# A change to a kernel

A Trainium2 kernel in raw Bass. Each change is traced through the code before it is run; then its result is given, and at the end why.

## The inputs

From the reference program:

~~~python
kernel_name = 'mk_sandwich_d1_jaxref_r4_b2c2d7'
_drawn_inputs = setup_inputs
def setup_inputs(seed: int=0):
    np.random.seed(seed)
    _w = jnp.asarray
    def _L0_attn_setup():
        import jax, jax.numpy as jnp
        import numpy as np
        import math
        B, T, D = (4, 1024, 512)
        H = 16
        HD = D // H
        L = 64
        K_TOP = 4
        key = jax.random.key(seed)
        ks = jax.random.split(key, 10)
        lim = 1.0 / math.sqrt(D)
        u = lambda k, shape: jax.random.uniform(k, shape, jnp.float32, -lim, lim)
        return {'hidden_states': jax.random.normal(ks[0], (B, T, D), jnp.float32), 'Wq': u(ks[1], (D, D)), 'bq': u(ks[2], (D,)), 'Wk': u(ks[3], (D, D)), 'bk': u(ks[4], (D,)), 'Wv': u(ks[5], (D, D)), 'bv': u(ks[6], (D,)), 'Wo': u(ks[7], (D, D)), 'bo': u(ks[8], (D,)), 'latent_keys': jax.random.normal(ks[9], (L, D), jnp.float32) * 0.1}
    _L0_attn_in = _L0_attn_setup()
    def _L0_ffn_setup():
        import jax, jax.numpy as jnp
        import numpy as np
        D_MODEL = 512
        D_EXPERT = 2048
        EPS = 1e-08
        def ternary_quant(w):
            scale = jnp.mean(jnp.abs(w)) + EPS
            q = jnp.clip(jnp.round(w / scale), -1.0, 1.0) * scale
            return w + jax.lax.stop_gradient(q - w)
        key = jax.random.key(seed)
        k_x, k_up, k_gate, k_down = jax.random.split(key, 4)
        std_in = 1.0 / np.sqrt(D_MODEL)
        std_exp = 1.0 / np.sqrt(D_EXPERT)
        return {'x': jax.random.normal(k_x, (4, 512, D_MODEL), dtype=jnp.float32), 'W_up': jax.random.normal(k_up, (D_EXPERT, D_MODEL), dtype=jnp.float32) * std_in, 'W_gate': jax.random.normal(k_gate, (D_EXPERT, D_MODEL), dtype=jnp.float32) * std_in, 'W_down': jax.random.normal(k_down, (D_MODEL, D_EXPERT), dtype=jnp.float32) * std_exp}
    _L0_ffn_in = _L0_ffn_setup()
    _d = {'L0_attn_hidden_states': _L0_attn_in['hidden_states'], 'L0_attn_Wq': _L0_attn_in['Wq'], 'L0_attn_bq': _L0_attn_in['bq'], 'L0_attn_Wk': _L0_attn_in['Wk'], 'L0_attn_bk': _L0_attn_in['bk'], 'L0_attn_Wv': _L0_attn_in['Wv'], 'L0_attn_bv': _L0_attn_in['bv'], 'L0_attn_Wo': _L0_attn_in['Wo'], 'L0_attn_bo': _L0_attn_in['bo'], 'L0_attn_latent_keys': _L0_attn_in['latent_keys'], 'L0_ffn_W_up': _L0_ffn_in['W_up'], 'L0_ffn_W_gate': _L0_ffn_in['W_gate'], 'L0_ffn_W_down': _L0_ffn_in['W_down']}
    _x0 = _d['L0_attn_hidden_states']
    _d['L0_attn_hidden_states'] = jax.random.normal(jax.random.fold_in(jax.random.key(seed), 1), (2, 2048, 512), dtype=_x0.dtype)
    del _x0
    return _d
def setup_inputs(seed=0):
    import zlib
    import numpy as np
    out = dict(_drawn_inputs(seed))
    spreads = {}
    factors = {'L0_attn_bq': 3.303}
    for name, (base, spread) in spreads.items():
        noise = np.random.default_rng([zlib.crc32(name.encode()), seed]).standard_normal(out[name].shape)
        drawn = base * np.exp(spread * noise) if base else spread * noise
        out[name] = jnp.asarray(drawn.astype(out[name].dtype))
    for name, factor in factors.items():
        out[name] = (out[name] * factor).astype(out[name].dtype)
    return out
~~~

## The kernel

This version passes the check below. Parts that the changes do not touch are left out, as marked.

~~~python
from contextlib import ExitStack
import concourse.bass as bass
from concourse import mybir
ALU = mybir.AluOpType
ACT = mybir.ActivationFunctionType
AX = mybir.AxisListType
F32 = mybir.dt.float32
F16 = mybir.dt.float16
U32 = mybir.dt.uint32
RMAX = bass.bass_isa.ReduceOp.max
RADD = bass.bass_isa.ReduceOp.add
P = 128
D = 512
KD = D // P
H = 16
HD = D // H
NL = 64
TOPK = 4
E = 2048
NE = E // P
TT = 4
CH = TT * P
PADS = 8 - TOPK
LW = NL + PADS
EPS = 1e-5
# ... lines 26 to 29 left out
WS = 2.0 ** 13
AS = 2.0 ** 5
PROJ = AS / (XS * WS)
# ... lines 33 to 69 stand in the diff
        def sb(name, shape, dt=F32):
            return ctx.enter_context(nc.sbuf_tensor(name, shape, dt))
        def sem(name):
            return ctx.enter_context(nc.semaphore(name))
        TU = sb("TU", [P, KD * E], F16)
        TG = sb("TG", [P, KD * E], F16)
        TD = sb("TD", [P, NE * D], F16)
        tu = TU[:, :].rearrange("p (k e) -> p k e", k=KD)
        tg = TG[:, :].rearrange("p (k e) -> p k e", k=KD)
        td = TD[:, :].rearrange("p (j d) -> p j d", j=NE)
        wT = [[sb(f"w{w}_{s}", [P, KD, D], F16) for s in ("hi", "lo")] for w in ("q", "v", "o")]
        latL = [sb(f"latL_{s}", [P, KD, 2 * NL], F16) for s in ("hi", "lo")]
        latV = [sb(f"latV_{s}", [P, H // 2, HD], F16) for s in ("hi", "lo")]
        bo_b = sb("bo_b", [P, D])
# ... lines 84 to 87 left out
        x1_kept = sb("x1_kept", [P, D])
        nby_kept = sb("nby_kept", [P, 1])
# ... lines 90 to 94 left out
        X1T = sb("X1T", [P, 2, KD, CH], F16)
# ... lines 96 to 109 left out
        mvf = sb("mvf", [P, 2, 2])
# ... lines 111 to 113 left out
        vaf = sb("vaf", [P, 2])
# ... lines 115 to 118 left out
        rcf = sb("rcf", [P, 2])
        nb1 = sb("nb1", [P, TT])
        nbx = sb("nbx", [P, 2])
        nby, nby_last = sb("nby", [P, TT]), sb("nby_last", [P, TT])
        nbf = sb("nbf", [P, 2])
# ... lines 124 to 142 left out
        tota = sb("tota", [P, 3])
        sw = sb("sw", [P, 3])
        hw = sb("hw", [P, 3])
# ... lines 146 to 151 stand in the diff
        def csem(name, n):
            PER[name] = n
            return sem(name)
        x_in_loaded = csem("x_in_loaded", 16)
        x_res_loaded = [sem(f"x_res_loaded{t}") for t in range(TT)]
        out_stored = [sem(f"out_stored{t}") for t in range(TT)]
        ln1_stats, ln1_mean, ln1_var, ln1_rstd, ln1_bias = (sem(f"ln1_{n}") for n in ("stats", "mean", "var", "rstd", "bias"))
        xn1_ready = sem("xn1_ready")
        x_hi, x_lo, x_t = sem("x_hi"), sem("x_lo"), [sem(f"x_t{s}") for s in range(2)]
        q_done, q32_ready, q_hi, q_lo = sem("q_done"), sem("q32_ready"), sem("q_hi"), sem("q_lo")
        v_read = sem("v_read")
        kept, nby_saved = sem("kept"), sem("nby_saved")
# ... lines 164 to 173 left out
        ln2_stats, ln2_mean, ln2_var, ln2_rstd, ln2_bias = (sem(f"ln2_{n}") for n in ("stats", "mean", "var", "rstd", "bias"))
        xn2_ready = sem("xn2_ready")
        x1_hi, x1_lo, x1_t = sem("x1_hi"), sem("x1_lo"), [sem(f"x1_t{s}") for s in range(2)]
        ug_done, tanh_ready, t1_ready, h32_ready = sem("ug_done"), sem("tanh_ready"), sem("t1_ready"), sem("h32_ready")
# ... lines 178 to 184 stand in the diff
        own_wait_pe = sem("own_wait_pe")
        aw_loaded = [sem(f"aw_loaded{n}") for n in range(7)]
        w_loaded = [sem(f"w_loaded{n}") for n in range(24)]
# ... lines 188 to 191 left out
        asum_done, tot_ready, tota_ready, tern_step = (sem(n) for n in ("asum_done", "tot_ready", "tota_ready", "tern_step"))
# ... lines 193 to 196 left out
        FREED = {"Q": (q32_ready, KD), "L": (l_ready, 8),
                 "DN": (f_sum, TT), "WT": (wt_lo, 3 * KD), "VW": (a32_ready, KD), "WO": (y_ready, TT)}
        def wait(eng, s, c, per, n):
            v = c * per + max(n, 0)
            if not isinstance(v, int) or v > 0:
                eng.wait_ge(s, v)
# ... lines 203 to 217 left out
        ASUM_DVE = (0, 1, 2, 3)
# ... lines 219 to 225 left out
        out_buf = [Lr[:, :, :].rearrange("p h l -> p (h l)")[:, D * s:D * s + D] for s in range(2)]
        def residual(is_last):
            return x_in if is_last else x1
        def split_buffers(kind, c, t):
            if kind == "first" and c == 0:
                return (qaT[t // 2][:, :, :].rearrange("p k t -> p (k t)").bitcast(F32)[:, (t % 2) * D:(t % 2 + 1) * D],
                        PT[:, 0, 2 * t:2 * t + 2, :].rearrange("p k t -> p (k t)"))
            if kind == "first" and c == 1:
                return xn[:, :], X1T[:, t // 2, 2 * (t % 2):2 * (t % 2) + 2, :].rearrange("p k t -> p (k t)")
            return xn[:, :], halves[:, t % 2, :]
# ... lines 236 to 249 left out
        WSCALE = (0, 2, 3)
        block = ctx.enter_context(nc.Block())
        @block.sync
        def _(sp):
# ... lines 254 to 271 left out
            sp.dma_start(raw_a[1].rearrange("p (m d) -> p m d", m=KD), Wv.rearrange("(m p) d -> p m d", p=P)).then_inc(aw_loaded[1], 16)
            sp.dma_start(raw_a[2].rearrange("p (m d) -> p m d", m=KD), Wo.rearrange("(m p) d -> p m d", p=P)).then_inc(aw_loaded[2], 16)
            load_ffn(1, Wg, *range(8))
            sp.dma_start(bo_b[:, :], bo.rearrange("(a d) -> a d", a=1).broadcast_to([P, D])).then_inc(aw_loaded[6], 16)
            def body(i, kind, att, ffn, nxt):
                def s1(t):
                    wait(sp, x_lo, i + 1, TT, t + 1)
                    sp.sem_inc(own_wait_sp, 1)
                    wait(sp, v_read, i, 1, 1)
                    sp.sem_inc(own_wait_sp, 1)
                    transpose_rows(XT, t, split_buffers(kind, 1, t)[1], x_t)
                def t2(c, t):
                    wait(sp, x1_lo, i + c, TT, t + 1)
                    sp.sem_inc(own_wait_sp, 1)
                    wait(sp, ug_done, i + c, NE, 0)
                    sp.sem_inc(own_wait_sp, 1)
                    if kind == "first" and t == 0:
                        for s in range(2):
                            sp.wait_ge(x_t[s], 64)
                    transpose_rows(X1T, t, halves[:, t % 2, :], x1_t)
                def pt(t):
                    wait(sp, p_lo, i, TT, t + 1)
                    sp.sem_inc(own_wait_sp, 1)
                    wait(sp, vw_done, i, KD, 0)
                    sp.sem_inc(own_wait_sp, 1)
                    sp.dma_start_transpose(PT[:, :, :, t * P:(t + 1) * P].rearrange("p s k t -> p (s k) t"),
                                           halves[:, :, :].rearrange("p s d -> p (s d)")).then_inc(p_t, 16)
                def out(t):
                    wait(sp, out_ready, i - 1, TT, t + 1)
                    sp.dma_start(chunk(ov, i - 1)[:, t, :], out_buf[t % 2]).then_inc(out_stored[t], 16)
                def reload(t):
# ... lines 303 to 309 stand in the diff
                    sp.wait_ge(tern_ready, q + 1)
                    sp.dma_start(stages[2][q], Wd.rearrange("(a p) (b e) -> a b p e", p=P, b=2)[q // 2, q % 2]).then_inc(w_loaded[16 + q], 16)
                if nxt:
                    wait(sp, xn1_ready, i, TT, TT)
                    sp.dma_start(x_in[:, :, :], chunk(xv, i + 1)).then_inc(x_in_loaded, 16)
                if kind == "first":
# ... lines 316 to 321 left out
                    sp.wait_ge(tp_done, 16)
                    for t in range(TT):
                        sp.dma_start(x1[:, t, :], xv[0, :, t, :]).then_inc(x_res_loaded[t], 16)
# ... lines 325 to 351 left out
        def _(pe):
            def body(i, kind, att, ffn, nxt):
                plan = plans[kind]
                j = i - 1
                def bank_of(what, c, n):
                    bank, before = plan[(what, c, n)]
# ... lines 358 to 362 left out
                def weights(w):
                    pe.wait_ge(aw_loaded[w], 16)
                    for m in range(KD):
                        bank = bank_of("WT", 0, KD * w + m)
# ... lines 367 to 395 left out
                def q(m):
                    bank = bank_of("Q", 0, m)
# ... lines 398 to 403 left out
                def logits(*tiles):
                    banks = {(t, b): ring[:, bank_of("L", 0, 2 * t + b), :].rearrange("p (a s q l) -> p a s q l", a=2, s=2, q=2)
                             for t in tiles for b in range(2)}
                    if kind == "first" and 0 in tiles:
                        pe.wait_ge(lat_lo, 1)
                    for g in range(KD):
                        if 0 in tiles:
                            wait(pe, q_lo, i, KD, g + 1)
                        for t in tiles:
                            for n, (a, c) in enumerate(((0, 0), (0, 1), (1, 0))):
                                for b in range(2):
                                    rows = slice(64 * b, 64 * b + 64)
                                    last = pe.matmul(banks[t, b][:, g // 2, :, g % 2, :], qaT[a][rows, g, t * P:(t + 1) * P],
                                                     latL[c][rows, g, :].rearrange("p (s l) -> p s l", s=2),
                                                     start=(n == 0), stop=(n == 2))
                                    if g == KD - 1 and n == 2:
                                        last.then_inc(l_done, 1)
                def v(m):
                    if m == 0 and kind == "first":
                        pe.wait_ge(wt_lo, 3 * KD)
                    last = project(1, bank_of("VW", 0, m), m, False)
                    if m == KD - 1:
                        last.then_inc(v_read, 1)
                def weigh(a):
# ... lines 428 to 433 left out
                    for n, (b, c) in enumerate(((0, 0), (0, 1), (1, 0))):
                        for r in range(4):
                            for s in range(2):
                                rows = slice(64 * s, 64 * s + 64)
                                last = pe.matmul(ring[32 * r:32 * r + 32, banks[s], :], latV[b][rows, 4 * a + r, :],
                                                 PT[rows, c, 4 * a + r, :], start=False, stop=(n == 2), skip_group_check=True)
                                if n == 2 and r == 3:
                                    last.then_inc(vw_done, 1)
                def wo(t):
                    bank = bank_of("WO", 0, t)
                    n = 0
                    for k in range(KD):
                        if t == 0:
                            wait(pe, a_lo, i, KD, k + 1)
                        for a, b in ((0, 0), (0, 1), (1, 0)):
                            n += 1
# ... lines 450 to 466 stand in the diff
                        if t == 0:
                            wait(pe, h_lo, j, NE, e + 1)
                        for a in range(2):
                            last = pe.matmul(ring[:, bank, :], hT[:, a, e, t * P:(t + 1) * P], td[:, e, :],
                                             start=(e == 0 and a == 0), stop=(e == NE - 1 and a == 1))
                    last.then_inc(dn_done, 1)
                if kind == "first":
# ... lines 474 to 476 left out
                if att:
                    for m in range(KD):
                        q(m)
                if kind == "first":
                    ternary(0)
                    ternary(1)
                if kind == "first":
                    logits(0, 1)
                    weights(1)
                    after = {3: [(weights, 2)], 5: [(logits, 2)], 8: [(logits, 3)], 15: [(v, 0)],
                             17: [(v, 1)], 19: [(v, 2)], 21: [(v, 3), (weigh, 0), (weigh, 1)],
                             23: [(wo, 0), (wo, 1), (wo, 2), (wo, 3)]}
                    for n in range(24):
                        if n >= 2:
                            ternary(n)
# ... lines 492 to 518 stand in the diff
            def body(i, kind, att, ffn, nxt):
                plan = plans[kind]
                j = i - 1
                def blocks(what, c, n):
                    return ring[:, plan[(what, c, n)][0], :].rearrange("p (k b) -> p k b", k=KD)
                def s1_rows(c, t):
                    wait(act, ln1_bias, i + c, 1, 1)
                    if kind == "first" and c == 0:
                        pass
                    elif t:
                        wait(act, x_lo, i + c, TT, t)
                    elif kind != "first":
                        wait(act, x1_lo, i - 1, TT, TT)
                    rows, half = split_buffers(kind, c, t)
                    act.activation(rows, x_in[:, t, :], ACT.Identity, scale=rs1[:, t:t + 1],
                                   bias=nb1[:, t:t + 1]).then_inc(xn1_ready, 1)
# ... lines 535 to 542 left out
                    act.activation(half[:, 0:D], rows, ACT.Copy).then_inc(x_hi, 1)
                def t2_rows(c, t):
                    wait(act, ln2_bias, i + c, TT, t + 1)
                    if t:
                        wait(act, x1_lo, i + c, TT, t)
                    elif nxt:
                        wait(act, x_lo, i + 1, TT, TT)
                    else:
                        wait(act, x1_lo, i - 1, TT, TT)
                    act.activation(xn[:, :], residual(kind == "last" and c == 0)[:, t, :], ACT.Identity, scale=rsx[:, t % 2:t % 2 + 1],
                                   bias=nbx[:, t % 2:t % 2 + 1]).then_inc(xn2_ready, 1)
                    wait(act, xn2_ready, i + c, TT, t + 1)
                    if t >= 2:
                        wait(act, x1_t[t % 2], i + c, 32, 16)
                    elif kind == "mid":
                        wait(act, x_t[t % 2], i + 1, 32, 32)
                    else:
                        wait(act, p_t, i, 16 * TT, 16 * TT)
                    act.activation(halves[:, t % 2, 0:D], xn[:, :], ACT.Copy).then_inc(x1_hi, 1)
                def weights_hi(w):
                    if w < 2:
                        act.wait_ge(scales, w + 1)
                    for m in range(KD):
                        act.wait_ge(wt_done, KD * w + m + 1)
                        act.activation(wT[w][0][:, :, m * P:(m + 1) * P], blocks("WT", 0, KD * w + m), ACT.Copy,
                                       scale=up[:, WSCALE[w]:WSCALE[w] + 1]).then_inc(wt_hi, 1)
                def latL_hi():
                    act.wait_ge(lat_done, 1)
                    act.wait_ge(zeroed, 1)
                    for hh in range(4):
                        rows = slice(HD * hh, HD * hh + HD)
                        last = act.activation(latL[0][rows, :, (hh % 2) * NL:(hh % 2 + 1) * NL],
                                              ug[rows, 0, 0:KD * NL].rearrange("p (g l) -> p g l", g=KD), ACT.Copy,
                                              scale=up[rows, 1:2])
                    last.then_inc(lat_hi, 1)
                def latV_hi():
                    for hh in range(2):
                        rows = slice(NL * hh, NL * hh + NL)
# ... lines 581 to 584 left out
                def abs_sum(*pieces):
                    for n in pieces:
                        act.wait_ge(w_loaded[n], 16)
                        before = n - len(ASUM_DVE)
# ... lines 589 to 606 left out
                def q(m):
# ... lines 608 to 612 left out
                    act.activation(p32[:, m % 2, :], ring[:, plan[("Q", 0, m)][0], :], ACT.Identity,
                                   scale=PROJ, bias=bqs[:, m:m + 1]).then_inc(q32_ready, 1)
# ... lines 615 to 617 left out
                def logits(*tiles):
                    for t in tiles:
                        for b in range(2):
                            wait(act, l_done, i, 8, 2 * t + b + 1)
                            if b == 0:
                                wait(act, p_ready, i, TT, t - 1)
                            act.activation(Lb[:, t % 2, :, :].rearrange("p (a b c) l -> p a b c l", a=2, b=2)[:, :, b, :, 0:NL],
                                           ring[:, plan[("L", 0, 2 * t + b)][0], :].rearrange("p (a c l) -> p a c l", a=2, c=4),
                                           ACT.Copy, scale=clo[:, 0:1]).then_inc(l_ready, 1)
# ... lines 627 to 632 left out
                def probs_hi(t):
# ... lines 634 to 636 left out
                    for s in range(2):
                        if t == 0 and ffn:
                            wait(act, x1_t[s], i - 1, 32, 32)
                    act.activation(halves[:, 0, :], Pb, ACT.Copy, scale=PS).then_inc(p_hi, 1)
                def vw(m):
# ... lines 642 to 646 left out
                    act.activation(p32[:, m % 2, :], ring[:, plan[("VW", 0, m)][0], :], ACT.Identity,
                                   scale=PROJ, bias=bvs[:, m:m + 1]).then_inc(a32_ready, 1)
# ... lines 649 to 651 left out
                def keep_residual():
                    wait(act, x1_ready, i, TT, 0)
                    wait(act, f_sum, j, TT, 0)
                    act.activation(x1_kept[:, :], x1[:, TT - 1, :], ACT.Copy).then_inc(kept, 1)
                def tanh(e):
                    wait(act, ug_done, j, NE, e + 1)
                    wait(act, h32_ready, j, NE, e - 1)
                    act.activation(ugt[:, e % 2, :], ug[:, 2 * (e % 2), :], ACT.Tanh, scale=cu[:, 0:1]).then_inc(tanh_ready, 1)
                def hidden_hi(e):
                    wait(act, h32_ready, j, NE, e + 1)
# ... lines 662 to 670 stand in the diff
                    weights_hi(0)
                    latL_hi()
                    abs_sum(4, 5, 6, 7)
# ... lines 674 to 679 stand in the diff
                    evict_ternary(1)
                    weights_hi(1)
                    after = {0: [(exp4, 0), (abs_sum, 8)], 1: [(exps, 0), (abs_sum, 9, 10)], 2: [(abs_sum, 11, 12)],
                             3: [(abs_sum, 13, 14)], 4: [(abs_sum, 15), (weights_hi, 2), (latV_hi,)], 5: [(probs_hi, 0), (exp4, 1)], 6: [(logits, 2), (exps, 1)],
# ... lines 684 to 690 stand in the diff
                        if n + 1 + AHEAD in BELOW_ACT:
                            sign(n + 1 + AHEAD)
                        for f, *a in after.get(n, ()):
                            f(*a)
                    return
                for e in range(NE):
                    if ffn:
                        tanh(e)
                        if e:
# ... lines 700 to 706 stand in the diff
                    if e in (3, 6, 11, 15):
                        exp4((3, 6, 11, 15).index(e))
                    if e in (5, 9, 13):
                        exps((5, 9, 13).index(e))
                    if e == 7:
                        probs_hi(0)
                        logits(2)
                    if e == 11:
                        probs_hi(1)
                        logits(3)
                    if e == 15:
                        probs_hi(2)
                if ffn:
                    hidden_hi(NE - 1)
                if att:
# ... lines 722 to 749 stand in the diff
            pool.memset(id32[:, :], 0.0).then_inc(id_zeroed, 1)
            pool.memset(nh[:, :], -0.5).then_inc(consts, 1)
            pool.wait_ge(id_zeroed, 1)
# ... lines 753 to 778 left out
            def body(i, kind, att, ffn, nxt):
                j = i - 1
                def low_q(m):
                    wait(pool, q_hi, i, KD, m + 1)
                    pool.tensor_tensor(qaT[1][:, m, :], p32[:, m % 2, :], qaT[0][:, m, :], ALU.subtract).then_inc(q_lo, 1)
                def low_a(m):
                    wait(pool, a_hi, i, KD, m + 1)
                    pool.tensor_tensor(qaT[1][:, m, :], p32[:, m % 2, :], qaT[0][:, m, :], ALU.subtract).then_inc(a_lo, 1)
                def shift(t):
                    wait(pool, replaced, i, TT, t + 1)
                    buf = Lb[:, t % 2, :, 0:NL]
                    pool.tensor_tensor(buf, buf, v8[:, t % 2, :, 0:1].broadcast_to([P, H, NL]), ALU.subtract).then_inc(shifted, 1)
                def normalise(t):
# ... lines 792 to 794 left out
                    pool.tensor_tensor(Pb.rearrange("p (h l) -> p h l", h=H), Lb[:, t % 2, :, 0:NL],
                                       r4[:, t % 2, :].rearrange("p (h a) -> p h a", a=1).broadcast_to([P, H, NL]),
                                       ALU.mult).then_inc(p_ready, 1)
                def hidden_lo(e):
                    wait(pool, h_hi, j, NE, e + 1)
                    pool.tensor_tensor(hT[:, 1, e, :], ugt[:, 2 + e % 2, :], hT[:, 0, e, :], ALU.subtract).then_inc(h_lo, 1)
                def rstd_y(t):
# ... lines 802 to 807 stand in the diff
                    all_sum(0)
                if att:
                    for m in range(KD):
                        low_q(m)
                        if kind == "first" and m == 2:
                            all_maxima(1)
                if kind == "first":
                    after = {0: [(shift, 0)], 3: [(normalise, 0)], 5: [(all_sum, 1), (shift, 1)], 7: [(normalise, 1)],
                             8: [(shift, 2)], 10: [(normalise, 2)], 12: [(shift, 3), (normalise, 3), (all_sum, 2), (ln1_rstd_of, i + 1)],
                             23: [(low_a, 0), (low_a, 1), (low_a, 2), (low_a, 3), (rstd_y, 0), (rstd_y, 1),
                                  (rstd_x, 0, 0), (rstd_x, 0, 1), (rstd_y, 2), (rstd_y, 3), (rstd_x, 0, 2), (rstd_x, 0, 3)]}
                    for n in range(24):
                        if n + 1 + AHEAD < 24:
                            below(n + 1 + AHEAD)
                        for f, *a in after.get(n, ()):
                            f(*a)
                    return
                for e in range(NE):
                    if ffn:
                        hidden_lo(e)
                    if not att:
                        continue
                    if e in (2, 6, 10, 14):
                        shift((2, 6, 10, 14).index(e))
                    if e in (4, 8, 12):
                        normalise((4, 8, 12).index(e))
                if nxt:
                    ln1_rstd_of(i + 1)
                if att:
# ... lines 837 to 848 stand in the diff
                    rstd_x(0, 0)
# ... lines 850 to 861 stand in the diff
            def maxima(src, s, v, col):
                dve.wait_ge(aw_loaded[s], v)
                dve.tensor_reduce(mx[:, col:col + 1], src, AX.X, ALU.max, apply_absolute_value=True).then_inc(mx_ready, 1)
            def powers(g):
                cols, one = slice(2 * g, 2 * g + 2), slice(g, g + 1)
                at = 6 * g
                dve.wait_ge(ma_ready, g + 1)
                dve.tensor_scalar(sc[:, cols], ma[:, cols], TINY, None, ALU.max).then_inc(sc_step, 1)
                dve.wait_ge(sc_step, at + 1)
                dve.tensor_scalar(sc[:, cols].bitcast(U32), sc[:, cols].bitcast(U32), 0x7F800000, None,
                                  ALU.bitwise_and).then_inc(sc_step, 1)
                dve.wait_ge(sc_step, at + 2)
                dve.reciprocal(inv[:, cols], sc[:, cols]).then_inc(sc_step, 1)
                dve.tensor_tensor(clo[:, one], sc[:, 2 * g:2 * g + 1], sc[:, 2 * g + 1:2 * g + 2], ALU.mult).then_inc(sc_step, 1)
                dve.wait_ge(sc_step, at + 4)
                dve.tensor_scalar(up[:, cols], inv[:, cols], WS, None, ALU.mult)
                dve.tensor_scalar(upb[:, one], inv[:, 2 * g:2 * g + 1], AS, None, ALU.mult).then_inc(sc_step, 1)
                dve.tensor_scalar(clo[:, one], clo[:, one], (float(HD) ** -0.5, 1.0)[g] / (AS * WS), None, ALU.mult).then_inc(sc_step, 1)
                dve.wait_ge(sc_step, at + 6)
                dve.tensor_scalar((bqs, bvs)[g][:, :], (bqc, bvc)[g][:, :], upb[:, one], None, ALU.mult).then_inc(scales, 1)
            def abs_sum(n):
                dve.wait_ge(w_loaded[n], 16)
                dve.tensor_reduce(asum[:, n:n + 1], stages[n // 8][n % 8], AX.X, ALU.add, apply_absolute_value=True).then_inc(own_asum, 1)
# ... lines 885 to 888 left out
            def tern_scale_of(w):
                dve.wait_ge(tota_ready, w + 1)
                dve.tensor_scalar(sw[:, w:w + 1], tota[:, w:w + 1], 1.0 / (E * D), QEPS, ALU.mult, ALU.add).then_inc(tern_step, 1)
                dve.wait_ge(tern_step, w + 1)
                dve.tensor_scalar(hw[:, w:w + 1], sw[:, w:w + 1], 0.5, None, ALU.mult)
                dve.tensor_scalar(nhw[:, w:w + 1], sw[:, w:w + 1], -0.5, None, ALU.mult).then_inc(tern_scale, 1)
                dve.wait_ge(tern_scale, w + 1)
            def ternarise(n):
# ... lines 897 to 901 left out
                elif n in BELOW_ACT:
# ... lines 903 to 905 left out
                dve.scalar_tensor_tensor(out=tern[n], in0=stages[w][q], scalar=hw[:, w:w + 1], in1=tern[n],
                                         op0=ALU.is_gt, op1=ALU.min if n in BELOW_ACT else ALU.subtract).then_inc(tern_ready, 1)
            def ffn_scales():
                dve.tensor_scalar(cu[:, :], sw[:, 0:1], 0.5 / XS, None, ALU.mult)
                dve.tensor_tensor(cf[:, 0:1], sw[:, 0:1], sw[:, 1:2], ALU.mult).then_inc(tern_step, 1)
                dve.wait_ge(tern_step, 4)
# ... lines 912 to 917 stand in the diff
                def blocks(what, c, n):
                    return ring[:, plan[(what, c, n)][0], :].rearrange("p (k b) -> p k b", k=KD)
                def ln1_stat(c):
# ... lines 921 to 930 left out
                    dve.tensor_scalar(va1[:, :], mv1[:, :, 1], XS ** -2, EPS * XS ** -2, ALU.mult, ALU.add).then_inc(ln1_var, 1)
                def ln1_biases(c):
                    wait(dve, ln1_rstd, i + c, 1, 1)
                    dve.scalar_tensor_tensor(out=nb1[:, :], in0=mv1[:, :, 0], scalar=-1.0, in1=rs1[:, :],
                                             op0=ALU.mult, op1=ALU.mult).then_inc(ln1_bias, 1)
                def s1_lo(c, t):
                    wait(dve, x_hi, i + c, TT, t + 1)
                    rows, half = split_buffers(kind, c, t)
                    dve.tensor_tensor(half[:, D:2 * D], rows, half[:, 0:D], ALU.subtract).then_inc(x_lo, 1)
                def weights_lo(w):
                    for m in range(KD):
                        dve.wait_ge(wt_hi, KD * w + m + 1)
                        dve.scalar_tensor_tensor(out=wT[w][1][:, :, m * P:(m + 1) * P], in0=blocks("WT", 0, KD * w + m),
                                                 scalar=up[:, WSCALE[w]:WSCALE[w] + 1],
                                                 in1=wT[w][0][:, :, m * P:(m + 1) * P],
                                                 op0=ALU.mult, op1=ALU.subtract).then_inc(wt_lo, 1)
                def keep_bias():
                    dve.tensor_copy(nby_kept[:, :], nby[:, TT - 1:TT]).then_inc(nby_saved, 1)
                def latL_lo():
                    dve.wait_ge(lat_hi, 1)
                    for hh in range(4):
                        rows = slice(HD * hh, HD * hh + HD)
# ... lines 953 to 957 left out
                def latV_lo():
                    dve.wait_ge(lat_hi, 2)
                    for hh in range(2):
                        rows = slice(NL * hh, NL * hh + NL)
# ... lines 962 to 992 left out
                def replace(t, b):
                    wait(dve, v8_ready, i, TT, t + 1)
                    wait(dve, p_raw, i, TT, t)
                    if ffn and t == 0 and b == 0:
                        for o in (2, 3):
                            wait(dve, out_stored[o], j, 16, 0)
# ... lines 999 to 1003 left out
                def sums(t):
                    wait(dve, e4_ready, i, TT, t + 1)
                    dve.tensor_reduce(s4[:, t % 2, :], d4[:, t % 2, :, :], AX.X, ALU.add).then_inc(sum_ready, 1)
# ... lines 1007 to 1009 left out
                def select(t):
                    wait(dve, e_ready, i, TT, t + 1)
                    buf = Lb[:, t % 2, :, 0:NL]
                    dve.scalar_tensor_tensor(out=buf, in0=Lr[:, :, 0:NL], scalar=HIT, in1=buf,
                                             op0=ALU.is_equal, op1=ALU.mult).then_inc(p_raw, 1)
                def probs_lo(t):
                    wait(dve, p_hi, i, TT, t + 1)
                    dve.scalar_tensor_tensor(out=halves[:, 1, :], in0=Pb, scalar=PS, in1=halves[:, 0, :],
                                             op0=ALU.mult, op1=ALU.subtract).then_inc(p_lo, 1)
                def f_a(t):
                    s = t % 2
                    wait(dve, dn_done, j, TT, t + 1)
                    dve.bn_stats(stf[:, s, :], ring[:, plan[("DN", -1, t)][0], :]).then_inc(f_stats, 1)
                    wait(dve, f_stats, j, TT, t + 1)
# ... lines 1024 to 1050 stand in the diff
                    if kind == "first" and t == 0:
                        dve.wait_ge(aw_loaded[6], 16)
                        dve.wait_ge(lat_lo, 2)
                    wait(dve, x1_ready, i, TT, t - 1)
                    dve.scalar_tensor_tensor(out=row[:, s, :], in0=ring[:, plan[("WO", 0, t)][0], :], scalar=clo[:, 1:2],
                                             in1=bo_b[:, :], op0=ALU.mult, op1=ALU.add).then_inc(y_ready, 1)
# ... lines 1057 to 1062 left out
                    dve.tensor_scalar(vay[:, s:s + 1], mvy[:, s, 1:2], EPS, None, ALU.add).then_inc(y_var, 1)
                def y_b(t):
# ... lines 1065 to 1071 left out
                    dve.scalar_tensor_tensor(out=buf, in0=row[:, s, :], scalar=rsy[:, s:s + 1], in1=buf, op0=ALU.mult, op1=ALU.add).then_inc(x1_ready, 1)
                    dve.tensor_scalar((nby_last if kind == "last" else nby)[:, t:t + 1], mvy[:, s, 0:1], rsy[:, s:s + 1], -1.0, ALU.mult, ALU.mult)
# ... lines 1074 to 1079 left out
                    dve.tensor_scalar(vax[:, s:s + 1], mvx[:, s, 1:2], XS ** -2, EPS * XS ** -2, ALU.mult, ALU.add).then_inc(ln2_var, 1)
# ... lines 1081 to 1151 left out
                for e in range(NE):
# ... lines 1153 to 1156 left out
                    if att:
                        for f, *a in AFTER[e]:
                            f(*a)
                if att:
                    probs_lo(2)
                if nxt:
                    ln1_stat(1)
                if att:
                    select(3)
                if nxt:
                    ln1_biases(1)
                if ffn:
                    f_a(0)
# ... lines 1170 to 1183 stand in the diff
                    y_b(0)
                    y_b(1)
                    y_c(0, 0)
# ... lines 1187 to 1189 left out
                    t2_lo(0, 0)
                    y_b(2)
                    t2_lo(0, 1)
# ... lines 1193 to 1204 stand in the diff
_INS = ["L0_attn_hidden_states", "L0_attn_Wq", "L0_attn_bq", "L0_attn_Wv", "L0_attn_bv", "L0_attn_Wo", "L0_attn_bo",
        "L0_attn_latent_keys", "L0_ffn_W_up", "L0_ffn_W_gate", "L0_ffn_W_down"]
def kernel(**inputs):
# ... lines 1208 to 1222 left out
~~~

## The check

Each version is built for the chip and then run in the instruction-level simulator with its race detector on. The run must end, and the outputs must be finite and agree with the reference within bounds. A version can fail by a data race, a semaphore race, a deadlock, NaN or inf, wrong values, a read of memory that it has not written, or a refusal by the build. The simulator fills memory that was never written with NaN and refuses most reads of bytes that still belong to an earlier tile.

## Change 1, to the kernel above

~~~diff
--- before.py
+++ after.py
@@ -33,37 +33,32 @@
 PS = 2.0 ** 11
 HS = 2.0 ** -26
 TINY = 2.0 ** -100
-def pe_order(kind):
-    att, ffn = kind != "tail", kind != "first"
-    o = []
+def ring_jobs(kind):
+    q = [("Q", 0, m) for m in range(KD)]
+    v = [("VW", 0, m) for m in range(KD)]
+    wo = [("WO", 0, t) for t in range(TT)]
+    lg = [("L", 0, n) for n in range(2 * TT)]
+    dn = [("DN", -1, t) for t in range(TT)]
+    wt = [("WT", 0, n) for n in range(3 * KD)]
     if kind == "first":
-        o += [("WT", 0, n) for n in range(KD)]
-    if att:
-        o += [("Q", 0, m) for m in range(KD)]
-        o += [("L", 0, n) for n in range(4)]
-        if kind == "first":
-            o += [("WT", 0, n) for n in range(KD, 3 * KD)]
-        o += [("L", 0, n) for n in range(4, 8)]
-    down = [("DN", -1, t) for t in range(TT)] if ffn else []
-    early = {"first": 0, "mid": 2, "last": 1, "tail": 4}[kind]
-    o += down[:early]
-    if att:
-        o += [("VW", 0, m) for m in range(KD)]
-        o += down[early:early + 1]
-        o += [("WO", 0, t) for t in range(TT)]
-        o += down[early + 1:]
-    return o
+        jobs = wt[:4] + q + lg[:4] + wt[4:] + lg[4:] + v + wo
+        return list(zip(jobs, [0, 1, 2, 3] * 7 + [1, 2, 3, 0]))
+    if kind == "mid":
+        jobs = q + lg + [v[0], v[1], dn[0], dn[1], v[2], v[3], dn[2]] + wo + [dn[3]]
+        return list(zip(jobs, [2, 3, 0, 1] + [2, 3, 0, 1] * 2 + [0, 1, 2, 3, 2, 3, 0, 1, 2, 3, 0, 1]))
+    if kind == "last":
+        jobs = q + lg + [v[0], v[1], dn[0], v[2], v[3], dn[1]] + wo + [dn[2], dn[3]]
+        return list(zip(jobs, [2, 3, 0, 1] + [2, 3, 0, 1] * 2 + [0, 1, 2, 3, 2, 0, 1, 3, 2, 0, 1, 3]))
+    return list(zip(dn, [2, 0, 1, 3]))
 def ring_plan(kind):
-    if kind == "first":
-        seq = pe_order(kind)
-        shift = -len(seq) % 4
-        return {job: ((n + shift) % 4, seq[n - 4] if n >= 4 else None) for n, job in enumerate(seq)}
-    if kind == "tail":
-        before = [(w, c - 1, n) for w, c, n in pe_order("last")[-4:]]
-    else:
-        before = [("WO", -1, 1), ("WO", -1, 2), ("WO", -1, 3), ("DN", -2, 3)]
-    seq = before + pe_order(kind)
-    return {seq[n]: (n % 4, seq[n - 4]) for n in range(4, len(seq))}
+    user, plan = {}, {}
+    if kind != "first":
+        for (w, c, n), bank in ring_jobs("last" if kind == "tail" else "mid"):
+            user[bank] = (w, c - 1, n)
+    for job, bank in ring_jobs(kind):
+        plan[job] = (bank, user.get(bank))
+        user[bank] = job
+    return plan
 def build(nc, x, Wq, bq, Wv, bv, Wo, bo, lat, Wu, Wg, Wd, out):
     NCH = x.shape[0] * x.shape[1] // CH
     with ExitStack() as ctx:
@@ -146,6 +141,7 @@
         nhw = sb("nhw", [P, 3])
         cu = sb("cu", [P, 1])
         cf = sb("cf", [P, 2])
+        cf2 = sb("cf2", [P, 1])
         ug = ctx.enter_context(nc.psum_tensor("ug", [P, 4, CH], F32))
         ring = ctx.enter_context(nc.psum_tensor("ring", [P, 4, CH], F32))
         PER = {}
@@ -178,7 +174,6 @@
         h_hi, h_lo = sem("h_hi"), sem("h_lo")
         dn_done = sem("dn_done")
         f_stats, f_mean, f_var, f_rstd, f_scale, f_bias, f_sum = (sem(f"f_{n}") for n in ("stats", "mean", "var", "rstd", "scale", "bias", "sum"))
-        f_varc = sem("f_varc")
         out_ready = sem("out_ready")
         own_wait = sem("own_wait")
         own_wait_sp = sem("own_wait_sp")
@@ -303,7 +298,7 @@
                     if t == TT - 1:
                         wait(sp, kept, i - 1, 1, 1)
                     else:
-                        wait(sp, f_sum, i - 1, TT, t + 1)
+                        wait(sp, out_ready, i - 1, TT, t + 1)
                     sp.sem_inc(own_wait_sp, 1)
                     sp.dma_start(x1[:, t, :], chunk(xv, i)[:, t, :]).then_inc(x_res_loaded[t], 16)
                 def down_piece(q):
@@ -450,17 +445,20 @@
                             last = pe.matmul(ring[:, bank, :], qaT[a][:, k, t * P:(t + 1) * P], wT[2][b][:, k, :],
                                              start=(n == 1), stop=(n == 3 * KD))
                     last.then_inc(wo_done, 1)
-                def upgate(e):
-                    if e == 0:
+                def upgate(e, half=None):
+                    cols = slice(0, CH) if half is None else slice(half * 2 * P, half * 2 * P + 2 * P)
+                    if e == 0 and half is not None:
                         for s in range(2):
-                            wait(pe, x1_t[s], j, 32, 32)
-                    wait(pe, h32_ready, j, NE, e - 1)
+                            wait(pe, x1_t[s], j, 32, 16 * half + 16)
+                    if not half:
+                        wait(pe, h32_ready, j, NE, e - 1)
                     for s, w in ((0, tu), (1, tg)):
                         for k in range(KD):
                             for b in range(2):
-                                last = pe.matmul(ug[:, 2 * (e % 2) + s, :], w[:, k, e * P:(e + 1) * P], X1T[:, b, k, :],
+                                last = pe.matmul(ug[:, 2 * (e % 2) + s, cols], w[:, k, e * P:(e + 1) * P], X1T[:, b, k, cols],
                                                  start=(k == 0 and b == 0), stop=(k == KD - 1 and b == 1))
-                    last.then_inc(ug_done, 1)
+                    if half != 0:
+                        last.then_inc(ug_done, 1)
                 def down(t):
                     bank = bank_of("DN", -1, t)
                     for e in range(NE):
@@ -492,27 +490,36 @@
                         for f, *a in after.get(n, ()):
                             f(*a)
                     return
-                for e in range(NE):
+                for half in range(2):
+                    upgate(0, half)
+                    upgate(1, half)
+                for e in range(2, NE):
+                    if att and e == 2:
+                        logits(0, 1)
                     upgate(e)
-                    if att and e == 0:
-                        logits(0, 1)
                     if att and e == 6:
                         logits(2)
                     if att and e == 10:
                         logits(3)
-                early = {"mid": 2, "last": 1, "tail": 4}[kind]
-                for t in range(early):
-                    down(t)
-                if att:
-                    for m in range(KD):
-                        v(m)
+                if att:
+                    v(0)
+                    v(1)
+                    down(0)
+                    if kind == "mid":
+                        down(1)
+                    v(2)
+                    v(3)
                     weigh(0)
                     weigh(1)
-                    down(early)
+                    down(2 if kind == "mid" else 1)
                     for t in range(TT):
                         wo(t)
-                for t in range(early + 1, TT):
-                    down(t)
+                    if kind == "last":
+                        down(2)
+                    down(3)
+                else:
+                    for t in range(TT):
+                        down(t)
             bodies(pe, body)
         @block.scalar
         def _(act):
@@ -662,9 +669,11 @@
                     if e == 0:
                         wait(act, dn_done, j, TT, 0)
                     act.activation(hT[:, 0, e, :], ugt[:, 2 + e % 2, :], ACT.Copy).then_inc(h_hi, 1)
-                def out_rows(t):
-                    wait(act, f_sum, j, TT, t + 1)
-                    act.activation(out_buf[t % 2], out_buf[t % 2], ACT.Identity, bias=nbf[:, t % 2:t % 2 + 1]).then_inc(out_ready, 1)
+                def f_rows(t):
+                    wait(act, f_bias, j, TT, t + 1)
+                    wait(act, out_stored[(t + 2) % 4], j, 16, 16 if t >= 2 else 0)
+                    act.activation(out_buf[t % 2], ring[:, plan[("DN", -1, t)][0], :], ACT.Identity, scale=rcf[:, t % 2:t % 2 + 1],
+                                   bias=nbf[:, t % 2:t % 2 + 1]).then_inc(f_sum, 1)
                 if kind == "first":
                     for t in range(TT):
                         s1_rows(0, t)
@@ -674,6 +683,8 @@
                 if att:
                     for m in range(KD):
                         q(m)
+                        if ffn and m < 2:
+                            t2_rows(-1, 2 + m)
                 if kind == "first":
                     logits(0, 1)
                     evict_ternary(0)
@@ -684,7 +695,7 @@
                              7: [(abs_sum, 16, 17)], 8: [(exp4, 2), (abs_sum, 18, 19)], 9: [(probs_hi, 1), (logits, 3), (exps, 2), (abs_sum, 20)],
                              10: [(abs_sum, 21, 22)], 11: [(exp4, 3), (abs_sum, 23)], 12: [(probs_hi, 2), (exps, 3)],
                              13: [(probs_hi, 3)], 17: [(s1_rows, 1, 0)], 19: [(s1_rows, 1, 1)], 21: [(s1_rows, 1, 2)],
-                             22: [(vw, 0), (vw, 1), (vw, 2), (vw, 3)], 23: [(s1_rows, 1, 3)], 24: [(t2_rows, 0, 0), (t2_rows, 0, 1), (t2_rows, 0, 2), (t2_rows, 0, 3)]}
+                             22: [(vw, 0), (vw, 1), (vw, 2), (vw, 3)], 23: [(s1_rows, 1, 3)], 24: [(t2_rows, 0, 0), (t2_rows, 0, 1)]}
                     for n in range(25):
                         if n > 2:
                             evict_ternary(n - 1)
@@ -700,7 +711,7 @@
                             hidden_hi(e - 1)
                     if not att:
                         continue
-                    if e == 0:
+                    if e == 1:
                         logits(0, 1)
                     if e == 1 and nxt:
                         keep_residual()
@@ -722,28 +733,30 @@
                     exps(3)
                     probs_hi(3)
                 if ffn:
-                    out_rows(0)
+                    f_rows(0)
                 if nxt:
                     s1_rows(1, 0)
                     s1_rows(1, 1)
-                if ffn and kind != "last":
-                    out_rows(1)
+                    f_rows(1)
                 if att:
                     for m in range(KD):
                         vw(m)
-                if kind == "last":
-                    out_rows(1)
                 if nxt:
                     s1_rows(1, 2)
                     s1_rows(1, 3)
-                    out_rows(2)
-                if att:
-                    for t in range(TT):
-                        t2_rows(0, t)
+                    f_rows(2)
+                else:
+                    f_rows(1)
+                if att:
+                    t2_rows(0, 0)
+                    t2_rows(0, 1)
+                if kind == "last":
+                    t2_rows(0, 2)
+                    t2_rows(0, 3)
                 if not nxt:
-                    out_rows(2)
+                    f_rows(2)
                 if ffn:
-                    out_rows(3)
+                    f_rows(3)
             bodies(act, body)
         @block.gpsimd
         def _(pool):
@@ -802,6 +815,17 @@
                     rstd(rsy[:, t % 2:t % 2 + 1], vay[:, t % 2:t % 2 + 1], 1, y_var, i, TT, t + 1, y_rstd)
                 def rstd_x(c, t):
                     rstd(rsx[:, t % 2:t % 2 + 1], vax[:, t % 2:t % 2 + 1], 1, ln2_var, i + c, TT, t + 1, ln2_rstd)
+                def f_out(t):
+                    wait(pool, f_sum, j, TT, t + 1)
+                    kept_row = kind == "mid" and t == TT - 1
+                    if kept_row:
+                        wait(pool, kept, j, 1, 1)
+                    pool.tensor_tensor(out_buf[t % 2], out_buf[t % 2],
+                                       x1_kept[:, :] if kept_row else residual(kind == "tail")[:, t, :], ALU.add).then_inc(out_ready, 1)
+                def s1_lo(c, t):
+                    wait(pool, x_hi, i + c, TT, t + 1)
+                    rows, half = split_buffers(kind, c, t)
+                    pool.tensor_tensor(half[:, D:2 * D], rows, half[:, 0:D], ALU.subtract).then_inc(x_lo, 1)
                 def rstd_f(t):
                     rstd(rsf[:, t % 2:t % 2 + 1], vaf[:, t % 2:t % 2 + 1], 1, f_var, j, TT, t + 1, f_rstd)
                 if kind == "first":
@@ -837,12 +861,22 @@
                     normalise(3)
                 if ffn:
                     rstd_f(0)
+                    f_out(0)
+                if nxt:
                     rstd_f(1)
+                    f_out(1)
+                    s1_lo(1, 0)
+                    s1_lo(1, 1)
                 if att:
                     for m in range(KD):
                         low_a(m)
                 if nxt:
+                    s1_lo(1, 2)
+                    s1_lo(1, 3)
                     rstd_f(2)
+                elif ffn:
+                    rstd_f(1)
+                    f_out(1)
                 if att:
                     rstd_y(0)
                     rstd_y(1)
@@ -850,12 +884,17 @@
                     rstd_x(0, 1)
                     rstd_y(2)
                     rstd_y(3)
+                if nxt:
+                    f_out(2)
+                if att:
                     rstd_x(0, 2)
                     rstd_x(0, 3)
                 if not nxt:
                     rstd_f(2)
+                    f_out(2)
                 if ffn:
                     rstd_f(3)
+                    f_out(3)
             bodies(pool, body)
         @block.vector
         def _(dve):
@@ -912,6 +951,8 @@
                 dve.scalar_tensor_tensor(out=cf[:, 1:2], in0=cf[:, 0:1], scalar=0.5 / (XS * XS * HS), in1=sw[:, 2:3],
                                          op0=ALU.mult, op1=ALU.mult).then_inc(tern_step, 1)
                 dve.wait_ge(tern_step, 5)
+                dve.tensor_tensor(cf2[:, :], cf[:, 1:2], cf[:, 1:2], ALU.mult).then_inc(tern_step, 1)
+                dve.wait_ge(tern_step, 6)
             def body(i, kind, att, ffn, nxt):
                 plan = plans[kind]
                 j = i - 1
@@ -1024,27 +1065,19 @@
                     dve.sem_inc(own_wait, 1)
                     dve.bn_aggr(mvf[:, s, :], stf[:, s, :]).then_inc(f_mean, 1)
                     wait(dve, f_mean, j, TT, t + 1)
-                    dve.tensor_scalar(vaf[:, s:s + 1], mvf[:, s, 1:2], cf[:, 1:2], cf[:, 1:2], ALU.mult, ALU.mult).then_inc(f_varc, 1)
-                    wait(dve, f_varc, j, TT, t + 1)
-                    dve.tensor_scalar(vaf[:, s:s + 1], vaf[:, s:s + 1], EPS, None, ALU.add).then_inc(f_var, 1)
-                def keeps(t):
-                    return kind == "mid" and t == TT - 1
+                    dve.tensor_scalar(vaf[:, s:s + 1], mvf[:, s, 1:2], cf2[:, :], EPS, ALU.mult, ALU.add).then_inc(f_var, 1)
                 def f_b(t):
                     s = t % 2
-                    if keeps(t):
-                        wait(dve, kept, j, 1, 1)
-                        wait(dve, nby_saved, j, 1, 1)
                     wait(dve, f_rstd, j, TT, t + 1)
-                    wait(dve, out_ready, j, TT, t - 1)
+                    wait(dve, f_sum, j, TT, t - 1)
                     dve.tensor_tensor(rcf[:, s:s + 1], rsf[:, s:s + 1], cf[:, 1:2], ALU.mult).then_inc(f_scale, 1)
                     wait(dve, f_scale, j, TT, t + 1)
+                    if kind == "mid" and t == TT - 1:
+                        shift = nby_kept[:, :]
+                    else:
+                        shift = (nby_last if kind == "tail" else nby)[:, t:t + 1]
                     dve.scalar_tensor_tensor(out=nbf[:, s:s + 1], in0=mvf[:, s, 0:1], scalar=rcf[:, s:s + 1],
-                                             in1=(nby_last[:, t:t + 1] if kind == "tail" else nby_kept[:, :] if keeps(t) else nby[:, t:t + 1]),
-                                             op0=ALU.mult, op1=ALU.subtract, reverse1=True).then_inc(f_bias, 1)
-                    wait(dve, out_stored[(t + 2) % 4], j, 16, 16 if t >= 2 else 0)
-                    dve.scalar_tensor_tensor(out=out_buf[s], in0=ring[:, plan[("DN", -1, t)][0], :], scalar=rcf[:, s:s + 1],
-                                             in1=x1_kept[:, :] if keeps(t) else residual(kind == "tail")[:, t, :],
-                                             op0=ALU.mult, op1=ALU.add).then_inc(f_sum, 1)
+                                             in1=shift, op0=ALU.mult, op1=ALU.subtract, reverse1=True).then_inc(f_bias, 1)
                 def y_a(t):
                     s = t % 2
                     wait(dve, wo_done, i, TT, t + 1)
@@ -1170,14 +1203,14 @@
                     f_b(0)
                 if att:
                     probs_lo(3)
-                if ffn:
+                if nxt:
                     f_a(1)
                     f_b(1)
-                if nxt:
-                    for t in range(TT):
-                        s1_lo(1, t)
                     f_a(2)
                     f_b(2)
+                elif ffn:
+                    f_a(1)
+                    f_b(1)
                 if att:
                     y_a(0)
                     y_a(1)
@@ -1193,12 +1226,17 @@
                     y_b(3)
                     y_c(0, 2)
                     y_c(0, 3)
+                if nxt:
+                    f_a(3)
+                if att:
                     t2_lo(0, 2)
+                if nxt:
+                    f_b(3)
+                if att:
                     t2_lo(0, 3)
                 if not nxt:
                     f_a(2)
                     f_b(2)
-                if ffn:
                     f_a(3)
                     f_b(3)
             bodies(dve, body)
~~~

### Trace

1. Hunks in order.
   - `ring_jobs`/`ring_plan`: explicit table of job to PSUM bank, with the previous user of each bank as predecessor.
   - `cf2` [P,1] added; `f_varc` removed.
   - SP `reload`: `f_sum` becomes `out_ready` for rows 0 to 2.
   - PE: `upgate` takes halves of X1T columns for e = 0, 1. `logits(0, 1)` moves to e == 2. v and down are reordered.
   - ACT: `out_rows` becomes `f_rows`, which reads the DN bank into `out_buf` and increments `f_sum`. `t2_rows(·, 2)` and `(·, 3)` move to the next body, between evictions of q. First loses its own rows 2 and 3.
   - Pool: new `f_out` (adds the residual, increments `out_ready`) and `s1_lo`.
   - DVE: `cf2` computed, `f_a` uses it, `f_b` stops at `f_bias`, `s1_lo` goes, `f_a(3)`, `t2_lo(0, 2)`, `f_b(3)`, `t2_lo(0, 3)` are interleaved.

2. Banks, mid. The 23 jobs are 4 Q, 8 L, 4 VW, 3 DN, 4 WO, 1 DN = 24, and the bank list is 4 + 8 + 12 = 24. After L: v0:0, v1:1, dn0:2, dn1:3, v2:2, v3:3, dn2:0, wo0..3: 1, 2, 3, 0, dn3:1. The first count of 23 was a slip. PE issues v0, v1, down 0, down 1, v2, v3, weigh, down 2, wo, down 3, the same order. The last list is 4 + 8 + 12, PE order v0 v1 d0 v2 v3 d1 wo d2 d3, which also matches. First: 4 + 4 + 4 + 8 + 4 + 4 + 4 = 32 jobs against 28 + 4 banks. Counts agree.

3. Does a bank's release still cover all its readers? `"DN": (f_sum, TT)` now comes from ACT's `f_rows`. That instruction waits for `f_bias`, and DVE increments `f_bias` after its `bn_stats` of the same bank. Both readers are finished at `f_sum`.

4. `cf2`: `cf[:, 1:2]` is read after `dve.wait_ge(tern_step, 5)`, and `cf2` is followed by `wait_ge(tern_step, 6)`. Three increments in `tern_scale_of`, two in `ffn_scales`, one new: 6. `var * cf2 + EPS` is the former two-step product. The scalar is [P,1] fp32, legal.

5. New Pool operations: `out_buf`, `x1`, `x1_kept`, `x_in`, `xn` and `halves` are SBUF; no PSUM operand reaches Pool. `f_rows` reads PSUM on ScalarE with [P,1] scale and bias, legal.

6. `x1_kept`: can ACT's `keep_residual` in body i overwrite it while Pool's `f_out(3)` of body i-1 reads it? Its wait is `wait(act, f_sum, j, TT, 0)`, now ACT's own count, which says nothing of Pool. But `logits(0, 1)` at e == 1 runs just before, and waits on `l_done`. PE issued those matmuls after `wait(pe, q_lo, i, KD, g + 1)`, and Pool's `low_q` of body i follows `f_out(3)` of body i-1. The Trainium skill's GPSIMD page says each core takes the next instruction only after its share of the last, so completion of `low_q` on all cores covers it. Ordered.

7. The removed wait on `nby_saved`: `nby_kept` is written and read by DVE alone, with many own-semaphore waits in between (`f_stats`, `f_mean`, `f_scale`). No stale read follows from that.

8. `t2_rows(-1, 2 + m)`, body i: `residual(kind == "last" and c == 0)` gives `x1` because c = -1. `reload(t)` of those rows waits for `out_ready` or `kept`, both later. For kind last, rows 2 and 3 of its own chunk run in its own body. Each row is produced once. The data are right; the placement needs to be checked against DVE.

9. Who needs row 2 before ACT reaches it? ACT in mid body i = 1 ends with: `f_rows(0)`, s1 0 and 1, `f_rows(1)`, vw, s1 2 and 3, `f_rows(2)`, `t2_rows(0, 0)`, `t2_rows(0, 1)`, then, under `if ffn:`, `f_rows(3)`. Only afterwards does body 2 start with `q(0)` and `t2_rows(-1, 2)`.

10. `f_rows(3)` in body 1 (j = 0) has `wait(act, f_bias, j, TT, t + 1)`: `f_bias` >= 4. The fourth increment is the last instruction of DVE's `f_b(3)`.

11. DVE in mid body 1 ends: `f_a(3)`, `t2_lo(0, 2)`, `f_b(3)`, `t2_lo(0, 3)`. `t2_lo`'s own body is left out. Its result is the low half from `halves`' high half, which `t2_rows` writes with `.then_inc(x1_hi, 1)`; ACT and SP then count its `x1_lo`. To be correct it must wait for row 2's `x1_hi`, count 4·1 + 3 = 7. ACT has produced 4 for chunk 0 (rows 2 and 3 at the start of body 1) plus rows 0 and 1 of chunk 1: 6.

12. The seventh comes from `t2_rows(-1, 2)` in body 2, behind `f_rows(3)` in ACT's queue. So ACT at `f_rows(3)` waits for DVE's `f_b(3)`; DVE at `t2_lo(0, 2)` waits for ACT's `t2_rows(-1, 2)`, which stands behind `f_rows(3)`. The PSUM page states that ScalarE and VectorE queues are strict FIFO, so neither can pass its blocked instruction. The cycle closes.

13. Can another line break it? `f_bias` is incremented only in `f_b`, and `x1_hi` only in `t2_rows`. `f_rows(3)` is not conditional on kind beyond `ffn`, true in mid. The input has 2·2048/512 = 8 chunks, so mid bodies exist. In kind first there is no `f_rows`, so its deferred rows are reached in body 1 and this cycle does not arise there. In last, rows 2 and 3 precede `f_rows(2)` and `f_rows(3)`, also free.

14. Up to that point, does body 1 run? v2 in bank 2 needs `f_sum` 1 from `f_rows(0)`, v3 needs `f_rows(1)`, both before `vw` on ACT. wo 3 in bank 0 needs `f_rows(2)`, whose `f_b(2)` precedes `y_a(0)` on DVE. dn3 in bank 1 needs only wo 0's `y_ready`. No earlier stall appears on the printed lines.

15. Weighing: the cycle of step 12 is independent of timing and met in the first mid body. The one unseen element is the `x1_hi` wait in `t2_lo`; without it the version would race instead. No race on the printed lines was found ahead of it. The forecast is a deadlock between ACT's `f_rows(3)` and DVE's `t2_lo(0, 2)`.

Verdict before the run: it deadlocks (chance of passing: 4 in 100).

### Result

The version deadlocked.

~~~text
DeadlockException: Deadlock detected!
simulate(): machine quiescent with 32 timeline(s) still parked — deadlock:
  core 0 I-1701: parked on SemWait { wait: SyncWait { sync_type: semaphore, id: 176, ant_name: Some("f_sum"), wait_mode: sem_ge_reg, wait_value: None, wait_reg: Some("PE_tmp_1023") }, receive_overhead_ns: 29 }
  core 0 I-3702: parked on SemWait { wait: SyncWait { sync_type: semaphore, id: 116, ant_name: Some("x_lo"), wait_mode: sem_ge_reg, wait_value: None, wait_reg: Some("Activation_tmp_3693") }, receive_overhead_ns: 8 }
  core 0 I-4324: parked on SemWait { wait: SyncWait { sync_type: semaphore, id: 176, ant_name: Some("f_sum"), wait_mode: sem_ge_reg, wait_value: None, wait_reg: Some("Pool_tmp_4319") }, receive_overhead_ns: 35 }
[cut]
~~~

## Trying a fix

The cut message parks PE on `f_sum`, ACT on `x_lo` and Pool on `f_sum`, all through registers. In the first mid body ACT runs `f_rows(0)`, `s1_rows(1, 0)`, `s1_rows(1, 1)`, `f_rows(1)`. `s1_rows(1, 1)` waits for the `x_lo` of Pool's `s1_lo(1, 0)`. The change put that behind `f_out(1)`, which waits for the second `f_sum` from `f_rows(1)`, so the cycle closes. PE most likely stands at `v(3)`, whose bank 3 awaits the same increment. Step 14 missed this. The repair must put both `s1_lo` calls ahead of `f_out(1)`; ACT's order may stay. Steps 9 to 12 describe a second cycle, which this one hides: `t2_lo(0, 2)` stands before `f_b(3)`, so `f_b(3)` must go first.

~~~diff
--- before.py
+++ after.py
@@ -865,7 +865,7 @@
                 if nxt:
                     rstd_f(1)
-                    f_out(1)
                     s1_lo(1, 0)
                     s1_lo(1, 1)
+                    f_out(1)
                 if att:
                     for m in range(KD):
@@ -1229,9 +1229,7 @@
                 if nxt:
                     f_a(3)
+                    f_b(3)
                 if att:
                     t2_lo(0, 2)
-                if nxt:
-                    f_b(3)
-                if att:
                     t2_lo(0, 3)
                 if not nxt:
~~~

Pool can now serve both `x_lo` increments before it needs `f_rows(1)`, and `f_b(3)` needs only `rstd_f(3)` and an `f_sum` count of 2 in its chunk, both reachable before the deferred rows. Counts and space do not change. The risk lies in the left-out order of SP, where `reload(2)` now depends on `f_out(2)` behind `rstd_y(3)`, and in a race in the deferred rows that the deadlock hid. Passing is more likely than not. Chance of passing: 72 in 100.

The patched version passed the check.

The run confirms a version without the deadlock; it was not run on a chip. The patch cures the fault and gives up the place of `f_out(1)` before both `s1_lo` calls and of `t2_lo(0, 2)` before `f_b(3)`. "The repair must put both `s1_lo` calls ahead of `f_out(1)`" is false: on the printed lines `s1_lo(1, 0)` alone frees `f_rows(1)`, though that smaller change was not run. The second hunk, never run alone, guesses at the left-out wait in `t2_lo`.

## Why change 1 failed

The deciding rule comes from the code's waits and from the Trainium skill's PSUM page: the ScalarE and GpSimdE queues are strict FIFO, so neither engine can pass its blocked instruction to reach the increment that the other needs. A chip would hang too. In the passing kernel DVE ran `s1_lo` and incremented `f_sum` itself in `f_b(1)`, without waiting for ACT's `out_rows(1)`.

The trace in hindsight. The forecast was right, but by a wrong cause. Step 14 decided it wrongly: "No earlier stall appears on the printed lines" is false, because `f_rows(1)` stands behind a wait for `x_lo` 9, and Pool reaches the `s1_lo(1, 0)` that gives it only after `f_sum` 2. Step 15's "a deadlock between ACT's `f_rows(3)` and DVE's `t2_lo(0, 2)`" therefore names a cycle that this run never reached. That second cycle is likely real, but it rests on the left-out wait in `t2_lo`, and no run showed it: the patched version removes both orders at once.

To carry over. When producers move to another in-order queue, write both queues side by side for one loop body and the start of the next, and check that no moved increment stands behind a wait whose only producer follows the consumer on the other queue. Finding one cycle late in a body does not clear the waits before it.
